# Four modulated 1D convolutions with blurs, and a residual add

A Trainium2 kernel in raw Bass, and a series of changes to it. Each change is traced through the code, then its result is given.

The kernel handles the batch as 16 pairs, with two samples of 64 channels stacked on 128 partitions. A setup phase computes styles and demodulation factors and transposes the taps. PE then composes, per pair, the later layers' filters that go through PSUM to `R_sb` and `Hw`, runs layer 0 into `p_lo` and `p_le`, and applies the composed taps in `product_2`, `product_1`, `product_1_mid` and `product_3`. ACT and DVE empty PSUM and fill small rings (`u`, `uu`, `s_sb`, `z_sb`, `Hw`), Pool sums tap blocks, copies them across partition halves and writes the separately computed row ends, and SP loads `xin` and stores `ot`. Every order between engines comes from counting semaphores, and ring slots are reused only after waits on their readers' counts.

## The inputs

The reference program's inputs, by name, type and shape:

~~~text
x: float32 [32, 64, 1024]
cond_512: float32 [32, 128]
L0_cond_weights: float32 [4, 64, 64, 3]
L0_cond_biases: float32 [4, 64]
L0_cond_mod_w: float32 [4, 64, 128]
L0_cond_mod_b: float32 [4, 64]
~~~

## The kernel

This version passes the check below.

~~~python
from contextlib import ExitStack
import concourse.bass as bass
from concourse import mybir
F32 = mybir.dt.float32
ACT = mybir.ActivationFunctionType
ALU = mybir.AluOpType
AX_X = mybir.AxisListType.X
P = 128
BLUR = (1, 3, 3, 1)
BLURS = (1, 6, 15, 20, 15, 6, 1)
V_A0, V_B0, V_E1, V_E2, V_D3, V_SB1, V_SB2, NVEC = range(8)
W_S0, W_D3, W_C, W_E2, W_A0, NPV = range(6)
def modulated_conv_kernel(nc, x, cond, weights, biases, mod_w, mod_b, out):
    B, C, L = x.shape
    LAYERS, _, _, K = weights.shape
    STYLE = cond.shape[1]
    PAIRS = B // 2
    SCALE2 = 1.0 / (C * K * K)
    SCALE = float(SCALE2 ** 0.5)
    EPS = 1e-8
    BP = B + 2
    NR, NF, NH = 3, 5, 7
    EDGE = 3
    XW = L + 6
    NO, NE = 259, 260
    NM, NQ = 256, 128
    BASE = 508
    LATE = 4
    NX, NO_T, NW = 5, 7, 3
    ctx = ExitStack()
    with ctx:
        def sb(name, shape, dt=F32):
            return ctx.enter_context(nc.sbuf_tensor(name, shape, dt))
        def ps(name, shape):
            return ctx.enter_context(nc.psum_tensor(name, shape, F32))
        def sem(name):
            return ctx.enter_context(nc.semaphore(name))
        def bufs(make, name, n, *a):
            return [make(f"{name}{s}", *a) for s in range(n)]
        ident = sb("ident", [P, P])
        wn = sb("wn", [C, LAYERS, C, K])
        mwn = sb("mwn", [P, 2, STYLE])
        cn = sb("cn", [B, STYLE])
        bn = sb("bn", [2 * LAYERS, C])
        biases2 = sb("biases2", [P, 2, LAYERS])
        mbias, bias = biases2[:, 0], biases2[:, 1]
        mwT = sb("mwT", [P, LAYERS, C])
        cT = sb("cT", [P, B])
        style = sb("style", [P, LAYERS, B])
        style2 = sb("style2", [P, LAYERS, B])
        wsq = sb("wsq", [C, LAYERS, C, K])
        wsum = sb("wsum", [C, LAYERS, C])
        wsumT = sb("wsumT", [C, LAYERS, C])
        dt_ = sb("dt_", [P, LAYERS, B])
        dq = sb("dq", [P, LAYERS, B])
        dr = sb("dr", [P, LAYERS, B])
        da = sb("da", [P, LAYERS, B])
        dm = sb("dm", [P, LAYERS, B])
        vec = sb("vec", [P, NVEC, BP])
        pvec = sb("pvec", [P, NPV, PAIRS])
        cid2 = sb("cid2", [C, 12, C])
        cid1 = sb("cid1", [C, 8, C])
        coef = sb("coef", [C, len(BLUR), 1])
        prod = sb("prod", [C, K, len(BLUR), C])
        F_st = sb("F_st", [P, NF + 3, C])
        V_st = sb("V_st", [P, K, C])
        G_mv = sb("G_mv", [P, K, C])
        w0T = sb("w0T", [P, K, C])
        w2T = sb("w2T", [P, K, C])
        sqrt_warm = sb("sqrt_warm", [P, 1])
        pe_warm = sb("pe_warm", [P, 256])
        y_st = sb("y_st", [P, 6, C])
        z_st = sb("z_st", [P, 3, P])
        o_st = sb("o_st", [P, 3, C])
        xe = sb("xe", [C, 2, B, 8])
        xse = sb("xse", [C, 2, B, 8])
        x0e = sb("x0e", [P, 2, B, 7])
        ye = sb("ye", [P, 2, B, 6])
        ze = sb("ze", [P, 2, B, 5])
        yc = sb("yc", [P, B])
        zc = sb("zc", [P, B])
        oe = sb("oe", [C, B, 2, EDGE])
        oep = sb("oep", [P, PAIRS, 2, EDGE])
        xin = bufs(sb, "xin", NX, [P, XW])
        w0s = bufs(sb, "w0s", 2, [P, K, C])
        u = bufs(sb, "u", 2, [P, 2, 3, 260])
        uu = bufs(sb, "uu", 2, [P, 2, 2, 2, NQ + 1])
        A_sb = sb("A_sb", [P, K, C])
        R_sb = bufs(sb, "R_sb", 2, [P, NR, C])
        Hw = bufs(sb, "Hw", NW, [P, 2, NH + 7, C])
        t_sb = bufs(sb, "t_sb", 2, [P, 2, NQ])
        s_sb = bufs(sb, "s_sb", 2, [P, 2, NM])
        z_sb = bufs(sb, "z_sb", 2, [P, 2, 2 * NM])
        e_sb = sb("e_sb", [P, 2, NM])
        ot = bufs(sb, "ot", NO_T, [P, L])
        p_m2 = ps("p_m2", [P, 2, 512])
        p_m13 = ps("p_m13", [P, 2, 2, 256])
        p_lo = ps("p_lo", [P, 2, 512])
        p_le = ps("p_le", [P, 2, 512])
        p_R, p_H, p_Ho = p_lo, p_le[:, 0], p_le[:, 1]
        padded = sem("padded")
        warm_made = sem("warm_made")
        zeroed = sem("zeroed")
        ident_made = sem("ident_made")
        w_loaded = sem("w_loaded")
        mw_loaded = sem("mw_loaded")
        cond_loaded = sem("cond_loaded")
        b_loaded = sem("b_loaded")
        e_loaded = sem("e_loaded")
        x_loaded = bufs(sem, "x_loaded", NX)
        put = {n: sem(f"put_{n}") for n in ("styleT", "bias", "w0T", "w2T", "wsumT", "style", "demod",
                                            "GT", "FT", "oT", "x0e", "ye", "ze", "oe", "yc", "zc", "oc")}
        coef_made = sem("coef_made")
        blur_step = sem("blur_step")
        copied = {n: sem(f"copied_{n}") for n in ("styleT", "wsumT", "w0T", "G_mv", "V_st", "F_st", "w2T", "o_st")}
        made = {n: sem(f"made_{n}") for n in ("cid", "bias", "wsum", "style2", "dt", "s0", "e2", "e1", "a0", "vec", "y_st", "z_st",
                                              "zc", "xse", "x0e", "ye", "ze", "yc", "c", "oe", "oep", "F_dup")}
        dve_step = sem("dve_step")
        act_step = sem("act_step")
        sqrt_done = sem("sqrt_done")
        w0s_made = sem("w0s_made")
        lo_done = sem("lo_done")
        le_done = sem("le_done")
        uo_made = sem("uo_made")
        ud_made = sem("ud_made")
        uu_made = sem("uu_made")
        A_made = sem("A_made")
        R_done = sem("R_done")
        R_evac = sem("R_evac")
        H_done = sem("H_done")
        H_evac = sem("H_evac")
        H_added = sem("H_added")
        H_sums1 = sem("H_sums1")
        H_sums = sem("H_sums")
        H_placed = sem("H_placed")
        H_crossed = sem("H_crossed")
        m2_done = sem("m2_done")
        m1_done = sem("m1_done")
        mid_done = sem("mid_done")
        m13_done = sem("m13_done")
        t_made = sem("t_made")
        s_made = sem("s_made")
        e_made = sem("e_made")
        z_made = sem("z_made")
        out_made = sem("out_made")
        edge_put = sem("edge_put")
        stored = bufs(sem, "stored", NO_T)
        def wait(eng, s, value):
            if value > 0:
                eng.wait_ge(s, value)
        def sum_blocks(eng, p):
            eng.wait_ge(H_added, p + 1)
            w = Hw[p % NW]
            eng.tensor_tensor(w[:, 0, 9:6:-1], w[:, 0, 2:7:2], w[:, 0, 1:6:2], ALU.add).then_inc(H_sums1, 1)
            eng.tensor_tensor(w[:, 0, 12:14], w[:, 0, 6:1:-4], w[:, 0, 4::-4], ALU.add).then_inc(H_sums, 1)
            eng.wait_ge(H_sums1, p + 1)
            eng.tensor_tensor(w[:, 0, 10], w[:, 0, 7], w[:, 0, 8], ALU.add).then_inc(H_sums, 1)
            eng.tensor_tensor(w[:, 0, 11], w[:, 0, 9], w[:, 0, 0], ALU.add).then_inc(H_sums, 1)
        def col(v, n):
            return vec[:, v, n:n + 1]
        def pcol(v, p):
            return pvec[:, v, p:p + 1]
        block = ctx.enter_context(nc.Block())
        @block.gpsimd
        def _(pool):
            pool.memset(ident[:], 0.0).then_inc(zeroed, 1)
            pool.wait_ge(zeroed, 1)
            pool.affine_select(out=ident[:], in_=ident[:], compare_op=ALU.not_equal, fill=1.0, base=0,
                               pattern=[[-1, P]], channel_multiplier=1).then_inc(ident_made, 1)
            for t in (z_st, xe, x0e, ye, ze, y_st):
                pool.memset(t[:], 0.0).then_inc(zeroed, 1)
            for j, v in enumerate(BLUR):
                pool.memset(coef[:, j], v / 4).then_inc(coef_made, 1)
            pool.wait_ge(made["e2"], 1)
            pool.wait_ge(w_loaded, 16)
            pool.wait_ge(zeroed, 7)
            pool.wait_ge(coef_made, len(BLUR))
            n = len(BLUR)
            for k in range(K):
                pool.tensor_tensor(prod[:, k], wn[:, 1, :, k].unsqueeze(1).to_broadcast([C, n, C]),
                                   coef[:].to_broadcast([C, n, C]), ALU.mult).then_inc(blur_step, 1)
            for k in range(K):
                pool.wait_ge(blur_step, K + k)
                pool.tensor_tensor(y_st[0:C, k:k + n], y_st[0:C, k:k + n], prod[:, k], ALU.add).then_inc(blur_step, 1)
            pool.wait_ge(blur_step, 2 * K)
            pool.tensor_copy(y_st[C:P, 4:6], y_st[0:C, 2:4]).then_inc(made["y_st"], 1)
            pool.wait_ge(copied["F_st"], 1)
            pool.tensor_copy(F_st[C:P, NF:], F_st[0:C, 0:3]).then_inc(made["F_dup"], 1)
            pool.wait_ge(copied["w2T"], 1)
            for dst, src in ((z_st[C:P, 0, 0:C], w2T[C:P, 0]), (z_st[0:C, 1, 0:C], w2T[0:C, 1]),
                             (z_st[0:C, 1, C:P], w2T[0:C, 0]), (z_st[C:P, 1, 0:C], w2T[C:P, 2]),
                             (z_st[C:P, 1, C:P], w2T[C:P, 1]), (z_st[0:C, 2, C:P], w2T[0:C, 2])):
                pool.tensor_copy(dst, src).then_inc(made["z_st"], 1)
            pool.wait_ge(made["s0"], 1)
            pool.wait_ge(e_loaded, 32)
            for side in range(2):
                pool.tensor_tensor(xse[:, side], xe[:, side],
                                   style[0:C, 0, :].unsqueeze(2).to_broadcast([C, B, 8]), ALU.mult)\
                    .then_inc(made["xse"], 1)
            def put_edges(p):
                pool.wait_ge(made["oep"], 2)
                wait(pool, stored[p % NO_T], 16 * (p // NO_T))
                ends = ot[p % NO_T][:]
                ends = bass.AP(ends.tensor, ends.offset, [list(ends.ap[0]), [L - EDGE, 2], [1, EDGE]])
                pool.tensor_copy(ends, oep[:, p]).then_inc(edge_put, 1)
            def place_H(p):
                w = Hw[p % NW]
                pool.wait_ge(H_sums, 3 * (p + 1))
                pool.tensor_copy(w[C:P, 1], w[0:C, 0]).then_inc(H_placed, 1)
                pool.wait_ge(H_placed, 2 * p - 1)
                pool.tensor_copy(w[0:C, 1], w[C:P, 0]).then_inc(H_placed, 1)
                pool.wait_ge(H_placed, 2 * p)
            for p in range(-1, PAIRS):
                if p + 2 < PAIRS:
                    sum_blocks(pool, p + 2)
                    place_H(p + 2)
                for q in range(LATE) if p == LATE - 1 else (p,) if p >= LATE else ():
                    put_edges(q)
        @block.sync
        def _(sp):
            sp.dma_start(mwn[:], mod_w.rearrange("(t l) c s -> (l c) t s", t=2)).then_inc(mw_loaded, 16)
            sp.dma_start(wn[:], weights.rearrange("l o i k -> o l i k")).then_inc(w_loaded, 16)
            def load(p):
                wait(sp, le_done, p - NX + 1)
                wait(sp, out_made, p - NX + 1)
                sp.dma_start(xin[p % NX][:, 1:1 + L], x[2 * p:2 * p + 2].rearrange("a c l -> (a c) l"))\
                    .then_inc(x_loaded[p % NX], 16)
            def store(p):
                sp.wait_ge(out_made, p + 1)
                sp.wait_ge(edge_put, p + 1)
                sp.dma_start(out[2 * p:2 * p + 2].rearrange("a c l -> (a c) l"), ot[p % NO_T][:])\
                    .then_inc(stored[p % NO_T], 16)
            sp.wait_ge(padded, NX)
            for p in range(4):
                load(p)
            sp.wait_ge(zeroed, 3)
            sp.dma_start(xe[:, 0, :, 1:8], x[:, :, 0:7].rearrange("b c n -> c b n")).then_inc(e_loaded, 16)
            sp.dma_start(xe[:, 1, :, 0:7], x[:, :, L - 7:L].rearrange("b c n -> c b n")).then_inc(e_loaded, 16)
            for p in range(PAIRS):
                if p + 4 < PAIRS:
                    sp.wait_ge(H_done, min(p + 3, PAIRS))
                    load(p + 4)
                if LATE - 1 <= p < 2 * LATE - 2:
                    store(2 * (p - LATE + 1))
                    sp.wait_ge(H_done, p + 4)
                    store(2 * (p - LATE + 1) + 1)
                if p >= 2 * LATE - 2:
                    store(p)
            for s in range(NO_T):
                sp.wait_ge(stored[s], 16 * len(range(s, PAIRS, NO_T)))
        @block.tensor
        def _(pe):
            def taps_transposed(l, bank, c0):
                for k in range(K):
                    for h in range(2):
                        ins = pe.matmul(bank[h * C:(h + 1) * C, c0 + k * C:c0 + (k + 1) * C],
                                        wn[:, l, :, k], ident[0:C, 0:C], start=True, stop=True)
                return ins
            def blurred_taps(l, bank, cid, n):
                for k in range(K):
                    for h in range(2):
                        b0 = 2 + h - k
                        ins = pe.matmul(bank[h * C:(h + 1) * C, 0:n * C], wn[:, l, :, k],
                                        cid[:, b0:b0 + 2 * n - 1:2, :], start=(k == 0), stop=(k == K - 1),
                                        skip_group_check=True)
                return ins
            b_m13 = [p_m13[:, h].rearrange("p a n -> p (a n)") for h in range(2)]
            pe.wait_ge(warm_made, 1)
            for _ in range(4):
                pe.matmul(p_le[:, 1, 0:256], pe_warm[:, 0:P], pe_warm[:], start=True, stop=True)
            pe.wait_ge(ident_made, 1)
            pe.wait_ge(mw_loaded, 16)
            pe.wait_ge(cond_loaded, 16)
            pe.transpose(p_m2[:, 0, 2 * P:2 * P + B], cn[:], ident[0:B, 0:B])
            for t in range(2):
                ins = pe.transpose(p_m2[:, 0, t * P:(t + 1) * P], mwn[:, t, :], ident[:])
            ins.then_inc(put["styleT"], 1)
            pe.wait_ge(b_loaded, 32)
            for h in range(2):
                ins = pe.matmul(p_le[h * C:(h + 1) * C, 1, 0:2 * LAYERS], bn[:], ident[0:2 * LAYERS, 0:2 * LAYERS],
                                start=True, stop=True)
            ins.then_inc(put["bias"], 1)
            pe.wait_ge(copied["styleT"], 1)
            for l in range(LAYERS):
                for h in range(2):
                    ins = pe.matmul(p_m2[h * C:(h + 1) * C, 1, l * B:(l + 1) * B], mwT[:, l], cT[:],
                                    start=True, stop=True, skip_group_check=True)
            ins.then_inc(put["style"], 1)
            pe.wait_ge(w_loaded, 16)
            taps_transposed(0, b_m13[0], 0).then_inc(put["w0T"], 1)
            pe.wait_ge(made["wsum"], 1)
            for l in range(LAYERS):
                ins = pe.transpose(p_lo[0:C, 0, l * C:(l + 1) * C], wsum[:, l, :], ident[0:C, 0:C])
            ins.then_inc(put["wsumT"], 1)
            for a in range(K):
                for h in range(2):
                    ins = pe.matmul(b_m13[1][h * C:(h + 1) * C, a * C:(a + 1) * C], wn[:, 3, :, K - 1 - a],
                                    ident[0:C, 0:C], start=True, stop=True)
            ins.then_inc(put["GT"], 1)
            pe.wait_ge(copied["wsumT"], 1)
            pe.wait_ge(made["style2"], 1)
            for l in range(LAYERS):
                for h in range(2):
                    ins = pe.matmul(p_m2[h * C:(h + 1) * C, 0, 256 + l * B:256 + (l + 1) * B], wsumT[:, l],
                                    style2[0:C, l, :], start=True, stop=True, skip_group_check=True)
            ins.then_inc(put["demod"], 1)
            def layer0(p, bank, n, first, done):
                for k in range(K):
                    for s in range(2):
                        rows = slice(s * C, (s + 1) * C)
                        for h in range(2):
                            i0 = h * BASE + first + k
                            ins = pe.matmul(bank[h * C:(h + 1) * C, s, 0:n], w0s[p % 2][rows, k, :],
                                            xin[p % NX][rows, i0:i0 + 2 * n - 1:2], start=(k == 0),
                                            stop=(k == K - 1), skip_group_check=True)
                ins.then_inc(done, 1)
            def layer0_odd(p):
                pe.wait_ge(w0s_made, p + 1)
                pe.wait_ge(x_loaded[p % NX], 16 * (p // NX + 1))
                wait(pe, uo_made, p)
                if p > 0:
                    pe.wait_ge(R_evac, 2 * (p + 1))
                wait(pe, e_made, p - 1)
                layer0(p, p_lo, NO, 1, lo_done)
            def layer0_even(p):
                wait(pe, ud_made, p)
                wait(pe, H_evac, min(p + 1, PAIRS))
                wait(pe, H_added, min(p + 1, PAIRS))
                layer0(p, p_le, NE, 0, le_done)
            def compose_R(p):
                pe.wait_ge(A_made, p + 1)
                wait(pe, R_evac, 2 * p)
                pe.wait_ge(uo_made, max(p, 1))
                for b, (even, odd) in enumerate((((slice(0, 3, 2), 0, 2), (slice(1, 2), 0, 1)),
                                                 ((slice(1, 2), 1, 1), (slice(0, 3, 2), 0, 2)),
                                                 ((slice(0, 3, 2), 1, 2), (slice(1, 3), 1, 2)))):
                    for s in range(2):
                        rows = slice(s * C, (s + 1) * C)
                        for h, (blocks, to, n) in enumerate((even, odd)):
                            ins = pe.matmul(p_R[h * C:(h + 1) * C, s, to * C:(to + n) * C], V_st[rows, K - 1 - b, :],
                                            A_sb[rows, blocks, :], start=(b == 0),
                                            stop=(b == K - 1), skip_group_check=True)
                ins.then_inc(R_done, 1)
            def compose_H(p):
                wait(pe, H_evac, p)
                wait(pe, H_added, p)
                pe.wait_ge(R_evac, 2 * (p + 1))
                pe.wait_ge(ud_made, max(p, 1))
                def part(bank, row, s, f, a, n, to, **k):
                    rows = slice(row * C, (row + 1) * C)
                    return pe.matmul(bank[s * C:(s + 1) * C, to * C:(to + n) * C], F_st[rows, f, :],
                                     R_sb[s][rows, a:a + n].rearrange("p a c -> p (a c)"), skip_group_check=True, **k)
                for c in range(NF):
                    for s in range(2):
                        part(p_H, 0, s, c, 0, 2 if c < 3 else 3, c, start=(c == 0), stop=(c == NF - 1))
                        if c < NF - 1:
                            part(p_Ho, 1, s, c, 0, 2, c + 1, start=(c == 0), stop=False)
                if p == 0:
                    pe.wait_ge(made["F_dup"], 1)
                for c in range(3):
                    for s in range(2):
                        ins = part(p_Ho, 1, s, NF + c, 2, 1, c + 2, start=False, stop=(c == 2))
                ins.then_inc(H_done, 1)
            def tap(p, h, s, blk):
                return Hw[p % NW][h * C:(h + 1) * C, 0 if h == s else 1, blk, :]
            def product(p, bank, j, blocks):
                for k, blk in enumerate(blocks):
                    for s in range(2):
                        for h in range(2):
                            ins = pe.matmul(bank(h)[s * C:(s + 1) * C], tap(p, h, s, blk),
                                            u[p % 2][h * C:(h + 1) * C, s, j, k:k + NM], start=(k == 0),
                                            stop=(k == len(blocks) - 1), skip_group_check=True)
                return ins
            def part(p, bank, blocks, moving):
                for k, blk in enumerate(blocks):
                    for s in range(2):
                        for h in range(2):
                            ins = pe.matmul(bank(h)[s * C:(s + 1) * C], tap(p, h, s, blk),
                                            moving(slice(h * C, (h + 1) * C), s, k), start=(k == 0),
                                            stop=(k == len(blocks) - 1), skip_group_check=True)
                return ins
            def product_2(p):
                if p == 0:
                    pe.wait_ge(H_crossed, 2)
                else:
                    pe.wait_ge(H_placed, 2 * p)
                pe.wait_ge(uo_made, p + 1)
                wait(pe, s_made, p)
                w, ww = u[p % 2], uu[p % 2]
                part(p, lambda h: p_m2[:, h, 0:NQ], (10, 11),
                     lambda rows, s, k: w[rows, s, 1, 2 * k + 1:2 * k + 2 * NQ:2])
                pe.wait_ge(uu_made, 2 * (p + 1))
                part(p, lambda h: p_m2[:, h, NQ:2 * NQ], (7, 9), lambda rows, s, k: ww[rows, s, 1, 0, k:k + NQ])
                part(p, lambda h: p_m2[:, h, 2 * NQ:3 * NQ], (8, 0), lambda rows, s, k: ww[rows, s, 1, 1, k:k + NQ])\
                    .then_inc(m2_done, 1)
            def product_1(p):
                if p < PAIRS - 1:
                    wait(pe, z_made, 2 * p)
                bank = p_m13[:, :, 0] if p < PAIRS - 1 else p_le[:, :, 0:NM]
                ww = uu[p % 2]
                part(p, lambda h: bank[:, h, 0::2], (6, 2), lambda rows, s, k: ww[rows, s, 0, 0, k:k + NQ])
                part(p, lambda h: bank[:, h, 1::2], (4, 0), lambda rows, s, k: ww[rows, s, 0, 1, k:k + NQ])\
                    .then_inc(m1_done, 1)
            def product_1_mid(p):
                pe.wait_ge(ud_made, p + 1)
                pe.wait_ge(uo_made, min(p + 2, PAIRS))
                pe.wait_ge(R_evac, 2 * min(p + 3, PAIRS))
                wait(pe, e_made, p)
                w = u[p % 2]
                part(p, lambda h: p_lo[:, h, 2 * NQ:3 * NQ], (12, 13),
                     lambda rows, s, k: w[rows, s, 0, 2 * k + 1:2 * k + 2 * NQ:2]).then_inc(mid_done, 1)
            def product_3(p):
                wait(pe, z_made, 2 * p)
                product(p, lambda h: p_m13[:, h, 1, 0:NM], 2, (5, 3, 1)).then_inc(m13_done, 1)
            layer0_odd(0)
            layer0(0, p_le, NE, 0, le_done)
            pe.wait_ge(copied["V_st"], 1)
            compose_R(0)
            pe.wait_ge(made["cid"], 1)
            pe.wait_ge(made["dt"], 1)
            blurred_taps(1, p_m2[:, 1], cid2, NF).then_inc(put["FT"], 1)
            taps_transposed(2, b_m13[0], 256).then_inc(put["w2T"], 1)
            pe.wait_ge(made["vec"], 1)
            for k in range(K):
                for h in range(2):
                    ins = pe.matmul(p_m2[h * C:(h + 1) * C, 0, 0:B], wn[:, 1, :, k], vec[0:C, V_B0, 0:B],
                                    start=(k == 0), stop=(k == K - 1), skip_group_check=True)
            ins.then_inc(put["yc"], 1)
            pe.wait_ge(copied["F_st"], 1)
            compose_H(0)
            compose_R(1)
            blurred_taps(3, b_m13[1], cid1, 3).then_inc(put["oT"], 1)
            pe.wait_ge(made["z_st"], 6)
            pe.wait_ge(made["yc"], 1)
            pe.wait_ge(copied["w2T"], 1)
            for k in range(3):
                ins = pe.matmul(p_m13[:, 0, 0, 0:B], z_st[:, k, :], yc[:], start=(k == 0), stop=(k == 2))
            ins.then_inc(put["zc"], 1)
            compose_H(1)
            pe.wait_ge(made["zc"], 1)
            pe.wait_ge(copied["o_st"], 1)
            for k in range(3):
                for h in range(2):
                    ins = pe.matmul(p_m13[h * C:(h + 1) * C, 1, 0, 0:B], o_st[:, k, :], zc[:], start=(k == 0),
                                    stop=(k == 2), skip_group_check=True)
            ins.then_inc(put["oc"], 1)
            p_e = p_m2[:, 0]
            def edge_x0():
                pe.wait_ge(made["xse"], 2)
                pe.wait_ge(zeroed, 7)
                for k in range(K):
                    for side in range(2):
                        ins = pe.matmul(p_e[side * C:(side + 1) * C, 0:B * 6], w0T[0:C, k, :],
                                        xse[:, side, :, k:k + 6], start=(k == 0), stop=(k == K - 1),
                                        skip_group_check=True)
                ins.then_inc(put["x0e"], 1)
            def edge_y():
                pe.wait_ge(made["x0e"], 1)
                pe.wait_ge(made["y_st"], 1)
                for k, rows in ((0, P), (2, C)):
                    c = 4 - 2 * k
                    ins = pe.matmul(p_e[:, 0:2 * B * 5], y_st[0:rows, c:c + 2, :].rearrange("p a c -> p (a c)"),
                                    x0e[0:rows, :, :, k:k + 5], start=(k == 0), stop=(k == 2))
                ins.then_inc(put["ye"], 1)
            def edge_z():
                pe.wait_ge(made["ye"], 1)
                for k in range(3):
                    ins = pe.matmul(p_e[:, 0:2 * B * 4], z_st[:, k, :], ye[:, :, :, k:k + 4],
                                    start=(k == 0), stop=(k == 2))
                ins.then_inc(put["ze"], 1)
            def edge_out():
                pe.wait_ge(made["ze"], 1)
                for k in range(3):
                    for side in range(2):
                        ins = pe.matmul(p_e[side * C:(side + 1) * C, 0:B * EDGE], o_st[:, k, :],
                                        ze[:, side, :, k:k + EDGE], start=(k == 0), stop=(k == 2),
                                        skip_group_check=True)
                ins.then_inc(put["oe"], 1)
            for p in range(PAIRS):
                if p + 1 < PAIRS:
                    layer0_odd(p + 1)
                    layer0_even(p + 1)
                if p == 1:
                    pe.wait_ge(made["x0e"], 1)
                if p == 2:
                    pe.wait_ge(made["ze"], 1)
                if p == 3:
                    pe.wait_ge(made["oe"], 1)
                if p + 2 < PAIRS:
                    compose_R(p + 2)
                product_2(p)
                if p == 0:
                    pe.wait_ge(made["c"], 2)
                product_1(p)
                if p + 2 < PAIRS:
                    compose_H(p + 2)
                if p < 3:
                    pe.wait_ge(s_made, p + 1)
                if p == 0:
                    edge_x0()
                if p == 1:
                    edge_y()
                if p == 2:
                    edge_out()
                product_1_mid(p)
                product_3(p)
                if p == 1:
                    edge_z()
        @block.scalar
        def _(act):
            def copy(o, a, signal=act_step):
                act.activation(o, a, ACT.Copy).then_inc(signal, 1)
            act.dma_start(cn[:], cond).then_inc(cond_loaded, 16)
            act.dma_start(bn[0:LAYERS], mod_b).then_inc(b_loaded, 16)
            act.dma_start(bn[LAYERS:2 * LAYERS], biases).then_inc(b_loaded, 16)
            act.wait_ge(padded, 1)
            act.activation(sqrt_warm[:], xin[0][:, 0:1], ACT.Sqrt)
            act.wait_ge(put["styleT"], 1)
            copy(cT[:], p_m2[:, 0, 2 * P:2 * P + B])
            copy(mwT[:], p_m2[:, 0, 0:2 * P].rearrange("p (l c) -> p l c", c=C), copied["styleT"])
            act.wait_ge(put["w0T"], 1)
            copy(w0T[:], p_m13[:, 0, 0, 0:3 * C].rearrange("p (k c) -> p k c", c=C), copied["w0T"])
            act.wait_ge(w_loaded, 16)
            V = wn[:, 2].rearrange("o i k -> o k i")
            copy(V_st[0:C], V)
            copy(V_st[C:P], V, copied["V_st"])
            act.wait_ge(put["wsumT"], 1)
            copy(wsumT[:], p_lo[0:C, 0, 0:LAYERS * C].rearrange("p (l c) -> p l c", c=C), copied["wsumT"])
            def scale_w0(p):
                wait(act, le_done, p - 1)
                act.activation(w0s[p % 2][:], w0T[:], ACT.Copy, scale=pcol(W_S0, p)).then_inc(w0s_made, 1)
            def make_A(p):
                wait(act, R_done, p)
                act.activation(A_sb[:, 0:K], G_mv[:], ACT.Copy, scale=pcol(W_E2, p)).then_inc(A_made, 1)
            def evac_R(p):
                act.wait_ge(R_done, p + 1)
                wait(act, H_done, p)
                for s in range(2):
                    act.activation(R_sb[s][:], p_R[:, s, 0:NR * C].rearrange("p (a c) -> p a c", c=C),
                                   ACT.Copy, scale=col(V_E1, p * 2 + s)).then_inc(R_evac, 1)
            def evac_odd(p):
                act.wait_ge(lo_done, p + 1)
                wait(act, m13_done, p - 1)
                act.activation(u[p % 2][:, :, 1, 0:NO], p_lo[:, :, 0:NO], ACT.Copy).then_inc(uo_made, 1)
            def evac_H(p):
                act.wait_ge(H_done, p + 1)
                wait(act, m13_done, p - NW + 1)
                wait(act, H_placed, 2 * (p - NW))
                act.activation(Hw[p % NW][:, 0, 0:NH], p_H[:, 0:NH * C].rearrange("p (a c) -> p a c", c=C), ACT.Copy,
                               scale=pcol(W_A0, p)).then_inc(H_evac, 1)
            def scale_2(p):
                act.wait_ge(m2_done, p + 1)
                wait(act, s_made, p - 1)
                act.activation(t_sb[p % 2][:], p_m2[:, :, 0:NQ], ACT.Identity, bias=pcol(W_C, p))\
                   .then_inc(t_made, 1)
            act.wait_ge(copied["w0T"], 1)
            act.wait_ge(made["s0"], 1)
            scale_w0(0)
            act.wait_ge(put["GT"], 1)
            copy(G_mv[:], p_m13[:, 1, 0, 0:K * C].rearrange("p (a c) -> p a c", c=C), copied["G_mv"])
            act.wait_ge(made["dt"], 1)
            act.activation(dq[:], dt_[:], ACT.Sqrt).then_inc(sqrt_done, 1)
            evac_odd(0)
            act.wait_ge(made["e2"], 1)
            act.wait_ge(copied["G_mv"], 1)
            act.wait_ge(padded, NX + 2)
            make_A(0)
            act.wait_ge(made["e1"], 1)
            evac_R(0)
            act.wait_ge(put["FT"], 1)
            act.activation(F_st[:, 0:NF], p_m2[:, 1, 0:NF * C].rearrange("p (a c) -> p a c", c=C), ACT.Copy,
                           scale=1.0 / 32).then_inc(copied["F_st"], 1)
            make_A(1)
            act.wait_ge(put["w2T"], 1)
            copy(w2T[:], p_m13[:, 0, 1, 0:3 * C].rearrange("p (k c) -> p k c", c=C), copied["w2T"])
            scale_w0(1)
            act.wait_ge(made["a0"], 1)
            evac_H(0)
            evac_R(1)
            act.wait_ge(H_sums, 3)
            act.activation(Hw[0][0:C, 1], Hw[0][C:P, 0], ACT.Copy).then_inc(H_crossed, 1)
            make_A(2)
            act.wait_ge(put["oT"], 1)
            act.activation(o_st[:], p_m13[:, 1, 0, 0:3 * C].rearrange("p (a c) -> p a c", c=C), ACT.Copy,
                           scale=0.125).then_inc(copied["o_st"], 1)
            evac_H(1)
            for p in range(PAIRS):
                if p + 1 < PAIRS:
                    evac_odd(p + 1)
                if p + 2 < PAIRS:
                    scale_w0(p + 2)
                if p == 0:
                    act.wait_ge(made["c"], 2)
                if p + 2 < PAIRS:
                    evac_R(p + 2)
                scale_2(p)
                if p + 3 < PAIRS:
                    make_A(p + 3)
                if p + 2 < PAIRS:
                    evac_H(p + 2)
        @block.vector
        def _(dve):
            n_step = [0]
            last = [None]
            def step(ins, name=None):
                if name:
                    ins.then_inc(made[name], 1)
                    last[0] = (made[name], 1)
                else:
                    n_step[0] += 1
                    ins.then_inc(dve_step, 1)
                    last[0] = (dve_step, n_step[0])
            def then():
                dve.wait_ge(*last[0])
            def tt(o, a, b, op, name=None):
                step(dve.tensor_tensor(o, a, b, op), name)
            def ts(o, a, s1, s2=None, op0=ALU.mult, op1=ALU.bypass, name=None):
                if s2 is None:
                    step(dve.tensor_scalar(o, a, s1, None, op0), name)
                else:
                    step(dve.tensor_scalar(o, a, s1, s2, op0, op1), name)
            def stt(o, a, s1, b, op0, op1, name=None):
                step(dve.scalar_tensor_tensor(out=o, in0=a, scalar=s1, in1=b, op0=op0, op1=op1), name)
            dve.memset(pe_warm[:], 0.0).then_inc(warm_made, 1)
            for b in range(NX):
                dve.memset(xin[b][:, 0:1], 0.0)
                dve.memset(xin[b][:, 1 + L:XW], 0.0).then_inc(padded, 1)
            for t in (vec, A_sb):
                dve.memset(t[:], 0.0).then_inc(padded, 1)
            for t in (cid2, cid1):
                dve.memset(t[:], 0.0).then_inc(padded, 1)
            dve.wait_ge(ident_made, 1)
            dve.wait_ge(padded, NX + 4)
            for cid, coefs in ((cid2, BLURS), (cid1, BLUR)):
                for j, v in enumerate(coefs):
                    ts(cid[:, 2 + j], ident[0:C, 0:C], float(v),
                       name="cid" if cid is cid1 and j == len(coefs) - 1 else None)
            dve.wait_ge(w_loaded, 16)
            tt(wsq[:], wn[:], wn[:], ALU.mult)
            then()
            step(dve.tensor_reduce(wsum[:], wsq[:], AX_X, ALU.add), "wsum")
            dve.wait_ge(put["bias"], 1)
            ts(biases2[:].rearrange("p j l -> p (j l)"), p_le[:, 1, 0:2 * LAYERS], 1.0, name="bias")
            dve.wait_ge(put["style"], 1)
            dve.wait_ge(made["bias"], 1)
            dve.wait_ge(padded, NX + 1)
            tt(style[:], p_m2[:, 1, 0:LAYERS * B].rearrange("p (l b) -> p l b", b=B),
               mbias.unsqueeze(2).to_broadcast([P, LAYERS, B]), ALU.add)
            then()
            tt(style2[:], style[:], style[:], ALU.mult, "style2")
            ts(pvec[0:C, W_S0], style[0:C, 0, 0:B:2], 1.0)
            ts(pvec[C:P, W_S0], style[C:P, 0, 1:B:2], 1.0, name="s0")
            def make_diffs(p):
                dve.wait_ge(le_done, p + 1)
                dve.wait_ge(uo_made, p + 1)
                wait(dve, m13_done, p - 1)
                even = p_le[:, :, 0:NO]
                even = bass.AP(even.tensor, even.offset, [list(even.ap[0]), list(even.ap[1]), [1, 2], [1, NO]])
                dve.tensor_tensor(u[p % 2][:, :, 0:3:2, 0:NO], even,
                                  u[p % 2][:, :, 1, 0:NO].unsqueeze(2).to_broadcast([P, 2, 2, NO]), ALU.subtract)\
                   .then_inc(ud_made, 1)
            def sum_taps(p):
                dve.wait_ge(H_evac, p + 1)
                w = Hw[p % NW]
                dve.scalar_tensor_tensor(out=w[:, 0, 1:6], in0=p_Ho[:, C:6 * C].rearrange("p (a c) -> p a c", c=C),
                                         scalar=pcol(W_A0, p), in1=w[:, 0, 1:6], op0=ALU.mult, op1=ALU.add)\
                   .then_inc(H_added, 1)
            def make_uu(p):
                dve.wait_ge(uo_made, p + 1)
                dve.wait_ge(ud_made, p + 1)
                wait(dve, m13_done, p - 1)
                for s in range(2):
                    even = u[p % 2][:, s, 0:2, 0:NO:2]
                    even = bass.AP(even.tensor, even.offset, [list(even.ap[0]), list(even.ap[1]), [2, 2], [2, NQ + 1]])
                    dve.tensor_tensor(uu[p % 2][:, s], even,
                                      u[p % 2][:, s, 0:2, 1:NO:2].unsqueeze(2).to_broadcast([P, 2, 2, NQ + 1]),
                                      ALU.subtract).then_inc(uu_made, 1)
            def add_parts(p):
                dve.wait_ge(t_made, p + 1)
                wait(dve, z_made, 2 * (p - 1))
                dve.tensor_tensor(s_sb[p % 2][:].rearrange("p h (j b) -> p h b j", b=2),
                                  p_m2[:, :, NQ:3 * NQ].rearrange("p h (b j) -> p h b j", b=2),
                                  t_sb[p % 2][:].unsqueeze(2).to_broadcast([P, 2, 2, NQ]), ALU.add).then_inc(s_made, 1)
            def add_mid(p):
                dve.wait_ge(mid_done, p + 1)
                dve.wait_ge(s_made, p + 1)
                wait(dve, z_made, 2 * p)
                dve.tensor_tensor(e_sb[:].rearrange("p h (j b) -> p h b j", b=2),
                                  p_lo[:, :, 2 * NQ:3 * NQ].unsqueeze(2).to_broadcast([P, 2, 2, NQ]),
                                  s_sb[p % 2][:].rearrange("p h (j b) -> p h b j", b=2), ALU.add).then_inc(e_made, 1)
            def finish(p):
                def parity(a, part, add):
                    dve.tensor_tensor(z_sb[p % 2][:, :, a::2], part, add[:], ALU.add).then_inc(z_made, 1)
                last = p == PAIRS - 1
                if last:
                    dve.wait_ge(m1_done, p + 1)
                else:
                    dve.wait_ge(m13_done, p + 1)
                dve.wait_ge(e_made, p + 1)
                wait(dve, out_made, p - 1)
                even = p_le[:, :, 0:NM] if last else p_m13[:, :, 0]
                parity(0, even, e_sb)
                if last:
                    dve.wait_ge(m13_done, p + 1)
                parity(1, p_m13[:, :, 1], s_sb[p % 2])
            def add_x(p):
                dve.wait_ge(z_made, 2 * (p + 1))
                wait(dve, stored[p % NO_T], 16 * (p // NO_T))
                n = (L - 2 * EDGE) // 2
                z = z_sb[p % 2][:]
                z = bass.AP(z.tensor, z.offset, [list(z.ap[0]), [2 * NM + EDGE + n - (EDGE + BASE), 2], [1, n]])
                dve.scalar_tensor_tensor(out=ot[p % NO_T][:, EDGE:L - EDGE].rearrange("p (h n) -> p h n", h=2), in0=z,
                                         scalar=pcol(W_D3, p),
                                         in1=xin[p % NX][:, EDGE + 1:L - EDGE + 1].rearrange("p (h n) -> p h n", h=2),
                                         op0=ALU.mult, op1=ALU.add).then_inc(out_made, 1)
            dve.wait_ge(put["demod"], 1)
            ts(dt_[:], p_m2[:, 0, 256:256 + LAYERS * B].rearrange("p (l b) -> p l b", b=B), SCALE2, EPS,
               ALU.mult, ALU.add, "dt")
            dve.wait_ge(sqrt_done, 1)
            def demodulation(l0, l1):
                of = slice(l0, l1)
                step(dve.reciprocal(dr[:, of], dq[:, of]))
                then()
                tt(da[:, of], dr[:, of], dt_[:, of], ALU.mult)
                then()
                stt(da[:, of], da[:, of], -0.5 * SCALE, dr[:, of], ALU.mult, ALU.mult)
                then()
                stt(dm[:, of], da[:, of], 1.5 * SCALE, dr[:, of], ALU.add, ALU.mult)
                then()
            halves = [(slice(s * C, (s + 1) * C), slice(s, B, 2)) for s in range(2)]
            demodulation(2, 3)
            for s, (rows, of) in enumerate(halves):
                tt(pvec[rows, W_E2], style[rows, 3, of], dm[rows, 2, of], ALU.mult, "e2" if s else None)
            tt(vec[:, V_E1, 0:B], style[:, 2, :], style[:, 1, :], ALU.mult, "e1")
            demodulation(0, 2)
            for s, (rows, of) in enumerate(halves):
                tt(pvec[rows, W_A0], dm[rows, 1, of], dm[rows, 0, of], ALU.mult, "a0" if s else None)
            ts(vec[:, V_B0, 0:B], dm[:, 1, :], bias[:, 0:1], name="vec")
            make_diffs(0)
            make_uu(0)
            demodulation(3, 4)
            tt(vec[:, V_E2, 0:B], style[:, 3, :], dm[:, 2, :], ALU.mult)
            tt(vec[:, V_A0, 0:B], dm[:, 1, :], dm[:, 0, :], ALU.mult)
            ts(vec[:, V_D3, 0:B], dm[:, 3, :], 1.0)
            for rows, of in halves:
                ts(pvec[rows, W_D3], dm[rows, 3, of], 1.0)
                stt(pvec[rows, W_C], dt_[rows, 3, of], 1.0 / SCALE2, dm[rows, 3, of], ALU.mult, ALU.mult)
            ts(vec[:, V_SB1, 0:B], style[:, 2, :], bias[:, 1:2])
            ts(vec[:, V_SB2, 0:B], style[:, 3, :], bias[:, 2:3])
            then()
            dve.wait_ge(put["yc"], 1)
            tt(yc[:], p_m2[:, 0, 0:B], vec[:, V_E1, 0:B], ALU.mult)
            then()
            stt(yc[:], vec[:, V_SB1, 0:B], 2.0, yc[:], ALU.mult, ALU.add, "yc")
            sum_taps(0)
            sum_blocks(dve, 0)
            dve.wait_ge(H_sums, 3)
            dve.tensor_scalar(Hw[0][C:P, 1], Hw[0][0:C, 0], 1.0, None, ALU.mult).then_inc(H_crossed, 1)
            dve.wait_ge(put["zc"], 1)
            tt(zc[:], p_m13[:, 0, 0, 0:B], vec[:, V_E2, 0:B], ALU.mult)
            then()
            tt(zc[:], zc[:], vec[:, V_SB2, 0:B], ALU.add, "zc")
            sum_taps(1)
            dve.wait_ge(put["oc"], 1)
            for s, (rows, of) in enumerate(halves):
                stt(pvec[rows, W_C], pvec[rows, W_C], bias[rows, 3:4], p_m13[rows, 1, 0, of], ALU.mult, ALU.add, "c")
            dve.wait_ge(zeroed, 7)
            def bc(v, rows, width):
                return vec[rows, v, 0:B].unsqueeze(2).to_broadcast([rows.stop - rows.start, B, width])
            lo, all_ = slice(0, C), slice(0, P)
            def edge(dst, src, rows, width, scale, offset, name, times=1.0):
                d = [dst[:, side, :, 1 - side:1 - side + width] for side in range(2)]
                for side in range(2):
                    tt(d[side], src(side, width), bc(scale, rows, width), ALU.mult)
                then()
                for side in range(2):
                    stt(d[side], bc(offset, rows, width), times, d[side], ALU.mult, ALU.add,
                        name if side and name else None)
            def one_after_the_other(side, width):
                return p_m2[:, 0, side * B * width:(side + 1) * B * width].rearrange("p (b n) -> p b n", n=width)
            def one_below_the_other(side, width):
                return p_m2[side * C:(side + 1) * C, 0, 0:B * width].rearrange("p (b n) -> p b n", n=width)
            def edge_x0():
                dve.wait_ge(put["x0e"], 1)
                edge(x0e[0:C], one_below_the_other, lo, 6, V_A0, V_B0, None)
                then()
                ts(x0e[C:P, :, :, 0:6], x0e[0:C, :, :, 1:7], 1.0, name="x0e")
            def edge_y():
                dve.wait_ge(put["ye"], 1)
                edge(ye, one_after_the_other, all_, 5, V_E1, V_SB1, None, 2.0)
                then()
                stt(ye[0:C, 0, :, 1], vec[0:C, V_SB1, 0:B], -0.25, ye[0:C, 0, :, 1], ALU.mult, ALU.add)
                stt(ye[C:P, 1, :, 4], vec[C:P, V_SB1, 0:B], -0.25, ye[C:P, 1, :, 4], ALU.mult, ALU.add, "ye")
            def edge_z():
                dve.wait_ge(put["ze"], 1)
                edge(ze, one_after_the_other, all_, 4, V_E2, V_SB2, "ze")
            def edge_out():
                dve.wait_ge(put["oe"], 1)
                for op in range(3):
                    for side in range(2):
                        d = oe[:, :, side, :]
                        if op == 0:
                            tt(d, one_below_the_other(side, EDGE), bc(V_D3, lo, EDGE), ALU.mult)
                        elif op == 1:
                            ts(d, d, bias[0:C, 3:4], op0=ALU.add)
                        else:
                            first = 4 if side else 1
                            tt(d, d, xe[:, side, :, first:first + EDGE], ALU.add, "oe" if side else None)
                    then()
                for s in range(2):
                    ts(oep[s * C:(s + 1) * C], oe[:, s:B:2], 1.0, name="oep")
            for p in range(PAIRS):
                if p + 1 < PAIRS:
                    make_diffs(p + 1)
                if p + 1 < PAIRS:
                    make_uu(p + 1)
                add_parts(p)
                if p == 0:
                    edge_x0()
                if p == 1:
                    edge_y()
                if p == 2:
                    edge_out()
                add_mid(p)
                if p + 2 < PAIRS:
                    sum_taps(p + 2)
                finish(p)
                add_x(p)
                if p == 1:
                    edge_z()
_INS = ["x", "cond_512", "L0_cond_weights", "L0_cond_biases", "L0_cond_mod_w", "L0_cond_mod_b"]
def kernel(**inputs):
    import numpy as _np
    import concourse.bacc as _bacc
    from concourse import mybir as _mybir
    from concourse.bass_utils import run_bass_kernel_spmd as _run
    nc = _bacc.Bacc("TRN2", target_bir_lowering=False, num_devices=1)
    arrays, args = {}, []
    for name in _INS:
        a = _np.ascontiguousarray(inputs[name])
        arrays[f"in_{name}_dram"] = a
        args.append(nc.dram_tensor(f"in_{name}_dram", a.shape, _mybir.dt.from_np(a.dtype), kind="ExternalInput").ap())
    shape = inputs["x"].shape
    args.append(nc.dram_tensor("out_0_dram", shape, _mybir.dt.float32, kind="ExternalOutput").ap())
    modulated_conv_kernel(nc, *args)
    r = _run(nc, [arrays], core_ids=[0])
    return r.results[0]["out_0_dram"]
~~~

## The check

Each version is built for the chip and then run in the instruction-level simulator with its race detector on. The run must end, and the outputs must be finite and agree with the reference within bounds. A version can fail by a data race (a PSUM bank conflict among them), a semaphore race, a deadlock, NaN or inf, wrong values, a read of memory that it has not written, or a refusal by the build. The simulator fills memory that was never written with NaN and refuses most reads of bytes that still belong to an earlier tile.

## Change 1, to the kernel above

~~~diff
--- before.py
+++ after.py
@@ -26,7 +26,7 @@
     NM, NQ = 256, 128
     BASE = 508
     LATE = 4
-    NX, NO_T, NW = 5, 7, 3
+    NX, NO_T, NW = 4, 7, 3
     ctx = ExitStack()
     with ctx:
         def sb(name, shape, dt=F32):
@@ -207,9 +207,7 @@
                 w = Hw[p % NW]
                 pool.wait_ge(H_sums, 3 * (p + 1))
                 pool.tensor_copy(w[C:P, 1], w[0:C, 0]).then_inc(H_placed, 1)
-                pool.wait_ge(H_placed, 2 * p - 1)
                 pool.tensor_copy(w[0:C, 1], w[C:P, 0]).then_inc(H_placed, 1)
-                pool.wait_ge(H_placed, 2 * p)
             for p in range(-1, PAIRS):
                 if p + 2 < PAIRS:
                     sum_blocks(pool, p + 2)
@@ -238,7 +236,6 @@
             sp.dma_start(xe[:, 1, :, 0:7], x[:, :, L - 7:L].rearrange("b c n -> c b n")).then_inc(e_loaded, 16)
             for p in range(PAIRS):
                 if p + 4 < PAIRS:
-                    sp.wait_ge(H_done, min(p + 3, PAIRS))
                     load(p + 4)
                 if LATE - 1 <= p < 2 * LATE - 2:
                     store(2 * (p - LATE + 1))
~~~

The change cuts the `xin` ring from five buffers to four, drops both waits on `H_placed` in Pool's `place_H`, and drops SP's wait on `H_done` before `load(p + 4)`. Two things are to be checked: whether a count of `2 * p` on `H_placed` still means both copies of pair p are done, and whether `load` overwrites an `xin` buffer only after its last reader.

`place_H` runs for pairs 1 to 15 and increments `H_placed` twice per call, so 2p increments end pair p. Each Q7 core works in order and an instruction completes when all eight cores are done, so no later copy's increment comes early. The count keeps its meaning. With `NX` 4, `load(p + 4)` waits for `le_done` and `out_made` at p + 1, which follow pair p's `layer0` matmuls and `add_x`; the refill is ordered.

The deleted waits also held Pool itself. In pair 1's second copy, `pool.tensor_copy(w[0:C, 1], w[C:P, 0])`, core 0 writes partitions 0–15 and reads 64–79. Next comes `sum_blocks(pool, 2)`, whose first add has core 4 reading partitions 64–79. Its wait, `H_added` at 3, comes from `sum_taps(2)` behind `evac_H(2)`, whose `H_placed` value is −2 and skipped.

The Trainium skill's "GPSIMD Engine Reference" says a core starts its next instruction while others still work on the previous one. Two cores can therefore read the same 16 partitions at once, a Pool race.

Verdict: it fails with a data race.

Result: the version failed with a data race.

~~~text
RaceCondition: Serialization hazard (Pool instruction with Q7 core 0 reading SBUF partitions 64-79 then Pool instruction with Q7 core 4 reading SBUF partitions 64-79): the earlier instruction is Pool instruction #39 and engine Pool is only synchronized with Pool instructions through #37 when the current instruction issues; two Q7 cores both reading, or both writing, the same 16 SBUF partitions at the same time can corrupt data and hang the Pool engine (seen on trn2 hardware). Make the Pool engine wait for the earlier instruction's completion before it issues the current one.
Earlier instruction:
I-103 :  PL TensorCopy out=[dt.float32@Hw1_set+896:[[1792, 64], [1, 896]]] in=[dt.float32@Hw1_set+114688:[[1792, 64], [1, 896]]]  update:S[H_placed]++1
Current instruction:
[cut]
~~~

## Change 2, to the kernel above

~~~diff
--- before.py
+++ after.py
@@ -26,7 +26,7 @@
     NM, NQ = 256, 128
     BASE = 508
     LATE = 4
-    NX, NO_T, NW = 5, 7, 3
+    NX, NO_T, NW = 4, 7, 3
     ctx = ExitStack()
     with ctx:
         def sb(name, shape, dt=F32):
@@ -132,7 +132,7 @@
         H_added = sem("H_added")
         H_sums1 = sem("H_sums1")
         H_sums = sem("H_sums")
-        H_placed = sem("H_placed")
+        H_placed = bufs(sem, "H_placed", NW)
         H_crossed = sem("H_crossed")
         m2_done = sem("m2_done")
         m1_done = sem("m1_done")
@@ -148,6 +148,8 @@
         def wait(eng, s, value):
             if value > 0:
                 eng.wait_ge(s, value)
+        def placed(p):
+            return p // NW + (p % NW > 0)
         def sum_blocks(eng, p):
             eng.wait_ge(H_added, p + 1)
             w = Hw[p % NW]
@@ -203,17 +205,10 @@
                 ends = ot[p % NO_T][:]
                 ends = bass.AP(ends.tensor, ends.offset, [list(ends.ap[0]), [L - EDGE, 2], [1, EDGE]])
                 pool.tensor_copy(ends, oep[:, p]).then_inc(edge_put, 1)
-            def place_H(p):
-                w = Hw[p % NW]
-                pool.wait_ge(H_sums, 3 * (p + 1))
-                pool.tensor_copy(w[C:P, 1], w[0:C, 0]).then_inc(H_placed, 1)
-                pool.wait_ge(H_placed, 2 * p - 1)
-                pool.tensor_copy(w[0:C, 1], w[C:P, 0]).then_inc(H_placed, 1)
-                pool.wait_ge(H_placed, 2 * p)
-            for p in range(-1, PAIRS):
+            sum_blocks(pool, 1)
+            for p in range(PAIRS):
                 if p + 2 < PAIRS:
                     sum_blocks(pool, p + 2)
-                    place_H(p + 2)
                 for q in range(LATE) if p == LATE - 1 else (p,) if p >= LATE else ():
                     put_edges(q)
         @block.sync
@@ -225,6 +220,12 @@
                 wait(sp, out_made, p - NX + 1)
                 sp.dma_start(xin[p % NX][:, 1:1 + L], x[2 * p:2 * p + 2].rearrange("a c l -> (a c) l"))\
                     .then_inc(x_loaded[p % NX], 16)
+            def place_H(p):
+                w = Hw[p % NW]
+                sp.wait_ge(H_sums, 3 * (p + 1))
+                sp.wait_ge(H_evac, p + 1)
+                sp.dma_start(w[C:P, 1], w[0:C, 0]).then_inc(H_placed[p % NW], 16)
+                sp.dma_start(w[0:C, 1], w[C:P, 0]).then_inc(H_placed[p % NW], 16)
             def store(p):
                 sp.wait_ge(out_made, p + 1)
                 sp.wait_ge(edge_put, p + 1)
@@ -236,9 +237,11 @@
             sp.wait_ge(zeroed, 3)
             sp.dma_start(xe[:, 0, :, 1:8], x[:, :, 0:7].rearrange("b c n -> c b n")).then_inc(e_loaded, 16)
             sp.dma_start(xe[:, 1, :, 0:7], x[:, :, L - 7:L].rearrange("b c n -> c b n")).then_inc(e_loaded, 16)
+            place_H(1)
             for p in range(PAIRS):
+                if p + 2 < PAIRS:
+                    place_H(p + 2)
                 if p + 4 < PAIRS:
-                    sp.wait_ge(H_done, min(p + 3, PAIRS))
                     load(p + 4)
                 if LATE - 1 <= p < 2 * LATE - 2:
                     store(2 * (p - LATE + 1))
@@ -383,7 +386,7 @@
                 if p == 0:
                     pe.wait_ge(H_crossed, 2)
                 else:
-                    pe.wait_ge(H_placed, 2 * p)
+                    pe.wait_ge(H_placed[p % NW], 32 * placed(p))
                 pe.wait_ge(uo_made, p + 1)
                 wait(pe, s_made, p)
                 w, ww = u[p % 2], uu[p % 2]
@@ -545,7 +548,7 @@
             def evac_H(p):
                 act.wait_ge(H_done, p + 1)
                 wait(act, m13_done, p - NW + 1)
-                wait(act, H_placed, 2 * (p - NW))
+                wait(act, H_placed[p % NW], 32 * placed(p - NW))
                 act.activation(Hw[p % NW][:, 0, 0:NH], p_H[:, 0:NH * C].rearrange("p (a c) -> p a c", c=C), ACT.Copy,
                                scale=pcol(W_A0, p)).then_inc(H_evac, 1)
             def scale_2(p):
@@ -591,9 +594,9 @@
                     scale_w0(p + 2)
                 if p == 0:
                     act.wait_ge(made["c"], 2)
+                scale_2(p)
                 if p + 2 < PAIRS:
                     evac_R(p + 2)
-                scale_2(p)
                 if p + 3 < PAIRS:
                     make_A(p + 3)
                 if p + 2 < PAIRS:
@@ -678,19 +681,21 @@
             def add_parts(p):
                 dve.wait_ge(t_made, p + 1)
                 wait(dve, z_made, 2 * (p - 1))
-                dve.tensor_tensor(s_sb[p % 2][:].rearrange("p h (j b) -> p h b j", b=2),
+                dve.tensor_tensor(s_sb[p % 2][:].rearrange("p h (b j) -> p h b j", b=2),
                                   p_m2[:, :, NQ:3 * NQ].rearrange("p h (b j) -> p h b j", b=2),
                                   t_sb[p % 2][:].unsqueeze(2).to_broadcast([P, 2, 2, NQ]), ALU.add).then_inc(s_made, 1)
             def add_mid(p):
                 dve.wait_ge(mid_done, p + 1)
                 dve.wait_ge(s_made, p + 1)
                 wait(dve, z_made, 2 * p)
-                dve.tensor_tensor(e_sb[:].rearrange("p h (j b) -> p h b j", b=2),
+                dve.tensor_tensor(e_sb[:].rearrange("p h (b j) -> p h b j", b=2),
                                   p_lo[:, :, 2 * NQ:3 * NQ].unsqueeze(2).to_broadcast([P, 2, 2, NQ]),
-                                  s_sb[p % 2][:].rearrange("p h (j b) -> p h b j", b=2), ALU.add).then_inc(e_made, 1)
+                                  s_sb[p % 2][:].rearrange("p h (b j) -> p h b j", b=2), ALU.add).then_inc(e_made, 1)
             def finish(p):
                 def parity(a, part, add):
-                    dve.tensor_tensor(z_sb[p % 2][:, :, a::2], part, add[:], ALU.add).then_inc(z_made, 1)
+                    to = z_sb[p % 2][:, :, a::2].rearrange("p h (j b) -> p h b j", b=2)
+                    dve.tensor_tensor(to, part, add[:].rearrange("p h (b j) -> p h b j", b=2), ALU.add)\
+                       .then_inc(z_made, 1)
                 last = p == PAIRS - 1
                 if last:
                     dve.wait_ge(m1_done, p + 1)
@@ -699,10 +704,10 @@
                 dve.wait_ge(e_made, p + 1)
                 wait(dve, out_made, p - 1)
                 even = p_le[:, :, 0:NM] if last else p_m13[:, :, 0]
-                parity(0, even, e_sb)
+                parity(0, even.rearrange("p h (b j) -> p h b j", b=2), e_sb)
                 if last:
                     dve.wait_ge(m13_done, p + 1)
-                parity(1, p_m13[:, :, 1], s_sb[p % 2])
+                parity(1, p_m13[:, :, 1].rearrange("p h (j b) -> p h b j", b=2), s_sb[p % 2])
             def add_x(p):
                 dve.wait_ge(z_made, 2 * (p + 1))
                 wait(dve, stored[p % NO_T], 16 * (p // NO_T))
~~~

The change moves the `Hw` cross-half copies to DMAs with per-slot `H_placed` semaphores, shrinks the `xin` ring, reorders `scale_2`, and stores `s_sb` and `e_sb` by parity plane. Two things are to be checked: whether the waits of `32 * placed(p)` match the DMAs issued on each slot, and whether `parity` reads `even` in the column order `product_1` writes.

SP's `place_H` serves pairs 1 to 15 with two DMAs of 16, so a slot gains 32 per pair. Slot 1 carries pairs 1, 4, 7 and `placed` gives 1, 2, 3; slot 2 carries 2, 5, 8 likewise; slot 0 starts with pair 3, where `placed(3)` is 1. In `evac_H`, `placed(p - NW)` is at most 0 for pairs 0 to 3, so nothing is awaited there. The waits match the DMAs.

`product_1` writes one part to `bank[:, h, 0::2]` and the other to `bank[:, h, 1::2]`, so result (b, j) lies in column 2j + b. `s_sb` and `e_sb` now hold (b, j) at 128b + j, and `to` sends it to position 2j + b; those agree. `even.rearrange("p h (b j) -> p h b j", b=2)` takes column 128b + j of `even`. For (0, 1) it fetches column 1, which is result (1, 0), where column 2 is due. Only columns 0 and 255 match.

`parity(1, ...)` keeps a `(j b)` view of the contiguous `product_3` columns. The `a` = 0 columns of `z_sb` get permuted products, and `add_x` carries them into the output.

Verdict: it gives wrong values.

Result: the version gave wrong values.

~~~text
output 0 (32, 64, 1024): relative error 5.314e-01 (under 2e-2 is asked for); farthest at (30, 45, 307): 8.26821517944336 for 1.2281928062438965
~~~

## Change 3, to the kernel above

~~~diff
--- before.py
+++ after.py
@@ -685,12 +685,14 @@
                 dve.wait_ge(mid_done, p + 1)
                 dve.wait_ge(s_made, p + 1)
                 wait(dve, z_made, 2 * p)
-                dve.tensor_tensor(e_sb[:].rearrange("p h (j b) -> p h b j", b=2),
+                dve.tensor_tensor(e_sb[:].rearrange("p h (b j) -> p h b j", b=2),
                                   p_lo[:, :, 2 * NQ:3 * NQ].unsqueeze(2).to_broadcast([P, 2, 2, NQ]),
-                                  s_sb[p % 2][:].rearrange("p h (j b) -> p h b j", b=2), ALU.add).then_inc(e_made, 1)
+                                  s_sb[p % 2][:].rearrange("p h (b j) -> p h b j", b=2), ALU.add).then_inc(e_made, 1)
             def finish(p):
                 def parity(a, part, add):
-                    dve.tensor_tensor(z_sb[p % 2][:, :, a::2], part, add[:], ALU.add).then_inc(z_made, 1)
+                    to = z_sb[p % 2][:, :, a::2].rearrange("p h (j b) -> p h b j", b=2)
+                    dve.tensor_tensor(to, part, add[:].rearrange("p h (b j) -> p h b j", b=2), ALU.add)\
+                       .then_inc(z_made, 1)
                 last = p == PAIRS - 1
                 if last:
                     dve.wait_ge(m1_done, p + 1)
@@ -699,10 +701,10 @@
                 dve.wait_ge(e_made, p + 1)
                 wait(dve, out_made, p - 1)
                 even = p_le[:, :, 0:NM] if last else p_m13[:, :, 0]
-                parity(0, even, e_sb)
+                parity(0, even.rearrange("p h (b j) -> p h b j", b=2), e_sb)
                 if last:
                     dve.wait_ge(m13_done, p + 1)
-                parity(1, p_m13[:, :, 1], s_sb[p % 2])
+                parity(1, p_m13[:, :, 1].rearrange("p h (j b) -> p h b j", b=2), s_sb[p % 2])
             def add_x(p):
                 dve.wait_ge(z_made, 2 * (p + 1))
                 wait(dve, stored[p % NO_T], 16 * (p // NO_T))
~~~

The change makes `add_mid` and `finish` treat `e_sb` and `s_sb` as two contiguous planes, and splits the PSUM operands and `z_sb` into matching four-dimensional views. Two things are to be checked: whether `add_parts` leaves `s_sb` in the order that `add_mid` and `parity` read, and whether the view of `even` follows the columns in which `product_1` writes its two parts.

`add_parts` writes `s_sb` through `"p h (j b) -> p h b j"` with `b=2`, so the sum for plane b and position j lies in column 2j + b. `add_mid` reads it through `"p h (b j) -> p h b j"`, column 128b + j. For (0, 1) the writer used column 2 and the reader takes column 1, which holds (1, 0). Only columns 0 and 255 agree. The `p_lo` term depends on j alone, so each other `e_sb` entry joins the right middle term to a foreign sum. `parity(1, ...)` adds `s_sb` through the same mistaken view.

`product_1` writes `bank[:, h, 0::2]` and `bank[:, h, 1::2]`, again column 2j + b, while `even` is viewed as `(b j)`, column 128b + j. This is a second fault. The `s_sb` fault is met first, because `finish(p)` waits for `e_made` at p + 1, which `add_mid(p)` raises after its misread.

No semaphore depends on column order, so all engines proceed. Both parities of `z_sb` hold displaced terms, and `add_x` writes wrong values into `ot`.

Verdict: it gives wrong values.

Result: the version gave wrong values.

~~~text
output 0 (32, 64, 1024): relative error 9.836e-01 (under 2e-2 is asked for); farthest at (10, 60, 298): 6.127194404602051 for -2.248121976852417
~~~

## Change 4, to the kernel above

~~~diff
--- before.py
+++ after.py
@@ -26,7 +26,7 @@
     NM, NQ = 256, 128
     BASE = 508
     LATE = 4
-    NX, NO_T, NW = 5, 7, 3
+    NX, NO_T, NW = 4, 7, 3
     ctx = ExitStack()
     with ctx:
         def sb(name, shape, dt=F32):
@@ -238,7 +238,6 @@
             sp.dma_start(xe[:, 1, :, 0:7], x[:, :, L - 7:L].rearrange("b c n -> c b n")).then_inc(e_loaded, 16)
             for p in range(PAIRS):
                 if p + 4 < PAIRS:
-                    sp.wait_ge(H_done, min(p + 3, PAIRS))
                     load(p + 4)
                 if LATE - 1 <= p < 2 * LATE - 2:
                     store(2 * (p - LATE + 1))
~~~

The change reduces the `xin` ring from five buffers to four and removes SP's wait on `H_done` before `load(p + 4)`. Two things are to be checked: whether the waits on `le_done` and `out_made` in `load` cover every reader of the `xin` buffer being refilled, and whether SP, now waiting on a later pair's `out_made`, always lets the loads and stores other engines need go out.

With `NX` 4, `load(p + 4)` refills the buffer of pair p and waits for `le_done` and `out_made` at p + 1. That buffer's loaded columns are read by the pair's odd and even `layer0` calls and by `add_x`. PE issues the odd part before the even part, and the Trainium skill's "TensorE: Matmul & The Clock Gate" states that matmuls complete in program order, so `le_done` covers both. `out_made` is attached to `add_x`. ACT's warm-up reads only `xin[0][:, 0:1]`, while the DMA fills `1:1 + L`. Every reader is covered, and `padded` still counts 4 buffers plus 4 tensors against waits of `NX` to `NX + 4`.

In trip p, SP waits for `add_x(p)`. DVE first runs `make_diffs(p + 1)`, so pair p + 1 must be loaded; loads 0 to p + 3 are already out. `add_x(p)` awaits `stored` only from p = 7, and then for store p − 7. Trips 3, 4 and 5 issue stores 0 to 5, and each trip p from 6 issues store p, so before trip p ≥ 7 stores 0 to p − 1 are out. The later `H_done` waits, 7 to 9, need x pairs 5 to 7, loaded in trips 1 to 3. Each store's `edge_put` comes from a Pool turn no later than SP's own trip, which waits at most for `sum_taps` of that same DVE trip and for stores seven pairs older. No circle forms.

Verdict: it passes the check.

Result: the version passed the check.

## Change 5, to the kernel above

~~~diff
--- before.py
+++ after.py
@@ -266,8 +266,10 @@
                 return ins
             b_m13 = [p_m13[:, h].rearrange("p a n -> p (a n)") for h in range(2)]
             pe.wait_ge(warm_made, 1)
-            for _ in range(4):
-                pe.matmul(p_le[:, 1, 0:256], pe_warm[:, 0:P], pe_warm[:], start=True, stop=True)
+            def zeros(n, columns):
+                for _ in range(n):
+                    pe.matmul(p_le[:, 0, 0:columns], pe_warm[:, 0:P], pe_warm[:, 0:columns], start=True, stop=True)
+            zeros(4, 256)
             pe.wait_ge(ident_made, 1)
             pe.wait_ge(mw_loaded, 16)
             pe.wait_ge(cond_loaded, 16)
@@ -280,6 +282,7 @@
                 ins = pe.matmul(p_le[h * C:(h + 1) * C, 1, 0:2 * LAYERS], bn[:], ident[0:2 * LAYERS, 0:2 * LAYERS],
                                 start=True, stop=True)
             ins.then_inc(put["bias"], 1)
+            zeros(1, P)
             pe.wait_ge(copied["styleT"], 1)
             for l in range(LAYERS):
                 for h in range(2):
@@ -297,6 +300,7 @@
                     ins = pe.matmul(b_m13[1][h * C:(h + 1) * C, a * C:(a + 1) * C], wn[:, 3, :, K - 1 - a],
                                     ident[0:C, 0:C], start=True, stop=True)
             ins.then_inc(put["GT"], 1)
+            zeros(2, P)
             pe.wait_ge(copied["wsumT"], 1)
             pe.wait_ge(made["style2"], 1)
             for l in range(LAYERS):
~~~

The change wraps the PE warm-up matmuls in a helper `zeros`, points them at `p_le[:, 0]` instead of `p_le[:, 1]`, and issues three more between the setup steps. Two things are to be checked: whether `p_le[:, 0]` holds no live value when each `zeros` call writes it, and whether the bias result in `p_le[:, 1]` reaches the vector engine intact and without a bank collision.

All `zeros` calls precede `layer0(0, p_le, NE, 0, le_done)` in PE's stream. Up to there nothing else writes `p_le[:, 0]`, and its first reader is `make_diffs(0)`, which waits for `le_done` at 1. That `layer0` call starts each region with `start=(k == 0)`, so the zeros are overwritten rather than added to. `pe_warm` is 256 columns wide, which covers widths 256 and `P`, and its memset is awaited through `warm_made`. Each call writes an idle bank.

The four PSUM tensors take 4 KiB each and fill all 16 KiB of a partition, so `p_le[:, 0]` and `p_le[:, 1]` are separate 2 KiB banks. The bias matmuls write `p_le[:, 1, 0:8]`, and DVE reads it behind `put["bias"]`. A following `zeros(1, P)` or `zeros(2, P)` writes only the other bank, and the Trainium skill's "PSUM — Partial Sum Buffer" says accesses to different banks do not collide. PE next writes `p_le[:, 1]` in `layer0`, behind `w0s_made`; ACT raises that after `made["s0"]`, which DVE raises after its `made["bias"]` wait. The bias arrives intact.

Verdict: it passes the check.

Result: the version passed the check.

## Change 6, to the kernel above

~~~diff
--- before.py
+++ after.py
@@ -486,22 +486,22 @@
                     pe.wait_ge(made["ze"], 1)
                 if p == 3:
                     pe.wait_ge(made["oe"], 1)
+                product_2(p)
                 if p + 2 < PAIRS:
                     compose_R(p + 2)
-                product_2(p)
                 if p == 0:
                     pe.wait_ge(made["c"], 2)
                 product_1(p)
-                if p + 2 < PAIRS:
-                    compose_H(p + 2)
                 if p < 3:
-                    pe.wait_ge(s_made, p + 1)
+                    pe.wait_ge(s_made, 2 * (p + 1))
                 if p == 0:
                     edge_x0()
                 if p == 1:
                     edge_y()
                 if p == 2:
                     edge_out()
+                if p + 2 < PAIRS:
+                    compose_H(p + 2)
                 product_1_mid(p)
                 product_3(p)
                 if p == 1:
~~~

The change issues `product_2` before `compose_R`, moves `compose_H` behind the edge matmuls, and doubles the `s_made` count that PE awaits in the first three pairs. Two things are to be checked: whether ACT's `evac_R(p + 2)`, ahead of `scale_2(p)`, can always proceed under the new PE order, and whether `s_made` can reach `2 * (p + 1)` while PE waits there.

In trip 0, ACT runs `evac_R(2)` before `scale_2(0)`, and `evac_R(2)` needs `R_done` at 3 from `compose_R(2)`. PE now issues `product_2(0)` first. That waits for `H_crossed`, `uo_made` at 1 and `uu_made` at 2, while its `s_made` value is 0 and skipped, so it needs nothing from `scale_2(0)`. `compose_R(2)` then finds `A_made` 3, `R_evac` 4 and `uo_made` 2, all raised by earlier ACT work. ACT proceeds, and this order holds.

`s_made` rises once per pair, in `add_parts`. After `product_1(0)`, PE waits at `pe.wait_ge(s_made, 2 * (p + 1))` for 2, while `add_parts(0)` has brought it to 1. The second increment belongs to `add_parts(1)` in DVE's trip 1. DVE, still in trip 0, enters `edge_x0` and waits for `put["x0e"]` at 1. PE raises that in its own `edge_x0`, behind the `s_made` wait.

PE thus waits for DVE's next trip, and DVE waits for PE's next step. `compose_H(2)` also stands behind PE's wait, so `H_done` stays at 2, and ACT's `evac_H(2)` and SP's trip 0 stop at 3. The machine deadlocks.

Verdict: it deadlocks.

Result: the version deadlocked.

~~~text
DeadlockException: Deadlock detected!
simulate(): machine quiescent with 17 timeline(s) still parked — deadlock:
  core 0 I-107: parked on SemWait { wait: SyncWait { sync_type: semaphore, id: 177, ant_name: Some("H_added"), wait_mode: sem_ge_imm, wait_value: Some(3), wait_reg: None }, receive_overhead_ns: 35 }
  core 0 I-108: parked on DeviceAcquire { device: Engine { engine: Pool, component: WAIT_STAGE }, role: OTHER, parts: DeviceParts { mask: 65535, mode: 0 } }
  core 0 I-110: parked on DeviceAcquire { device: Engine { engine: Pool, component: WAIT_STAGE }, role: OTHER, parts: DeviceParts { mask: 65535, mode: 0 } }
  core 0 I-111: parked on DeviceAcquire { device: Engine { engine: Pool, component: WAIT_STAGE }, role: OTHER, parts: DeviceParts { mask: 65535, mode: 0 } }
[cut]
~~~
